# A change to a kernel

A Trainium2 kernel in raw Bass. Each change is traced through the code before it is run; then its result is given, and at the end why.

## The inputs

From the reference program:

~~~python
kernel_name = 'mk_prb_d2_jaxref_r8_2739e7'
~~~

The reference program's inputs, by name, type and shape:

~~~text
L0_attn_hidden_states: float32 [4, 512, 256]
L0_attn_w_qkv: float32 [768, 256]
L0_attn_b_qkv: float32 [768]
L0_attn_w_out: float32 [256, 256]
L0_attn_b_out: float32 [256]
L0_ffn_gate_weight: float32 [16, 256]
L0_ffn_w_gate: float32 [16, 256, 176]
L0_ffn_w_up: float32 [16, 256, 176]
L0_ffn_w_down: float32 [16, 176, 256]
L0_ffn_ws_gate: float32 [256, 352]
L0_ffn_ws_up: float32 [256, 352]
L0_ffn_ws_down: float32 [352, 256]
L1_attn_w_qkv: float32 [384, 256]
L1_attn_b_qkv: float32 [384]
L1_attn_w_out: float32 [256, 256]
L1_attn_b_out: float32 [256]
L1_ffn_W1: float32 [7, 256, 256]
L1_ffn_Wg: float32 [7, 256, 256]
L1_ffn_W2: float32 [7, 256, 256]
L1_ffn_Ws1: float32 [256, 256]
L1_ffn_Wsg: float32 [256, 256]
L1_ffn_Ws2: float32 [256, 256]
L1_ffn_gate_w: float32 [256, 7]
L1_ffn_gate_b: float32 [7]
L1_ffn_biases: float32 [7]
~~~

## The kernel

This version passes the check below. Parts that the changes do not touch are left out, as marked.

~~~python
import concourse.bass as bass
from concourse import mybir
from contextlib import ExitStack
P = 128
B, S, H = 4, 512, 256
T = B * S
TT = T // P
KH = H // P
QT = S // P
E0, TOP0, F0, FS0 = 16, 4, 176, 352
E1, TOP1, F1 = 7, 3, 256
NE, TOP, F = (E0, E1), (TOP0, TOP1), (F0, F1)
NPAIR = tuple(-(-(T * k // P + e - 1) // 2) for e, k in zip(NE, TOP))
PAD = 4 * P
ROWS = tuple(-(-2 * n * P // PAD) * PAD for n in NPAIR)
HX = H + 2
WD = 2 * KH * P + H
WC = 2 * KH * P
WR0 = 2 * 2 * F0 + 2 * H
WE0 = WR0 + 2 * 2 * F0 + H
WE1 = KH * 2 * WD
NCH1 = (E1 + 1) * KH
NFS0, NFS1 = 3, F1 // P
# ... lines 24 to 33 left out
def program(nc, x_in, aw0_in, aw1_in, ws0_in, moe0_in, moe1_in, pad_in, const_in, bias_in, out):
# ... lines 35 to 37 left out
    with ctx:
# ... lines 39 to 43 left out
        SM, M = 4096, 6688
# ... lines 45 to 55 left out
        eid = place("eid", SM + 2368, [P, 80], i32)
# ... lines 57 to 70 left out
        def areas(l, cols):
            e, k = NE[l], TOP[l]
            shapes = {"r8": [TT, 8], "m8": [TT, 8], "i8": [TT, 8], "fi": [TT, k], "oh": [TT, k, e], "mask": [TT, e],
                      "tmp": [TT, k, e], "scan0": [25, e], "scan1": [25, e], "base": [TT, e], "cmpb": [2 * NPAIR[l] * e]}
            return {n: place(f"{n}_{l}", cols[n], [P] + s, u32 if n == "i8" else f32) for n, s in shapes.items()}
# ... lines 76 to 81 left out
        wexp = [place("wexp0", M, [P, E0 * WE0], f32r), place("wexp1", M, [P, E1 * WE1], f32r)]
# ... lines 83 to 89 left out
        two = ((xn0, M + WE0 * E0), (on1, M + 21504))
# ... lines 91 to 99 left out
        yg = [[place(f"yg{l}_{b}", c, [P, TOP[l], QT, H]) for b, c in enumerate(at)] for l, at in
# ... lines 101 to 110 left out
        before, ones = const[:, CF0:CF0 + P], const[:, CF0 + P:CF0 + 2 * P]
# ... lines 112 to 141 left out
        (w0_hi, w0_lo), _ = attention_weights(0, AW0, 3 * H, E0)
        (w1_hi, w1_lo), _ = attention_weights(1, AW1, H + 2 * NG * HD, E1 + 1)
# ... lines 144 to 155 left out
        qs = [tr(S) for _ in range(2)]
        km = [tr(R, S) for _ in range(4)]
# ... lines 158 to 170 left out
        s_dve, s_xb, s_ve, s_rt = sem("s_dve"), sem("s_xb"), sem("s_ve"), sem("s_rt")
# ... lines 172 to 177 left out
        f_gu, f_s, f_h, f_hi, f_lo, f_dn, f_y = (sem(n) for n in ("f_gu", "f_s", "f_h", "f_hi", "f_lo", "f_dn", "f_y"))
        s_out, f_half = sem("s_out"), sem("f_half")
# ... lines 180 to 183 left out
        m_raw, m_whi, m_wlo, m_ps = [sem(f"m_raw{i}") for i in range(4)], sem("m_whi"), sem("m_wlo"), sem("m_ps")
# ... lines 185 to 188 left out
        m_yg, m_fin = [sem(f"m_yg{b}") for b in range(B)], sem("m_fin")
        def pairs(l, n):
            return n + l * NPAIR[0]
        def pairs_by_two(l, step, n):
            return step * (n + l * (NPAIR[0] // 2))
        def blocks_of(l, j):
            return 1 if l == 0 and j == NPAIR[0] - 1 else 2
        def landed(l, i, n):
            before_it = NPAIR[0] // 2 if l else 0
            short = i == (NPAIR[0] - 1) % 2 and n + before_it >= NPAIR[0] // 2
# ... lines 199 to 205 left out
        def scattered(l, n):
            return n + l * 16 * TT * TOP0
        def choices(l, n):
            return 2 * (n + l * TOP0)
        def sums(l, b):
            return b if l == 0 else B - 1 + b
# ... lines 212 to 232 left out
        def expert0(e):
            return wexp[0][:, e * WE0:(e + 1) * WE0]
# ... lines 235 to 249 left out
        def pair_rows(l, j):
            return xg[l][j * 2 * P:(j * 2 + blocks_of(l, j)) * P, :].rearrange("(n p) h -> p n h", p=P)
# ... lines 252 to 254 left out
        def _(sp):
# ... lines 256 to 274 left out
            def load_results(l, b, k):
                r = k * T + b * S
                sp.dma_start(yg[l][b][:, k], yk[l][r:r + S, :].rearrange("(p t) h -> p t h", t=QT)).then_inc(m_yg[b], 16)
            for e in range(9):
                load_expert(e)
            sp.wait_ge(m_scat, scattered(0, 16 * TT * TOP0))
# ... lines 281 to 289 left out
            for i in range(2):
                sp.wait_ge(m_st[i], landed(0, i, NPAIR[0] // 2))
# ... lines 292 to 328 left out
            sp.wait_ge(m_scat, scattered(1, 16 * TT * TOP1))
# ... lines 330 to 333 left out
            for i in range(2):
                sp.wait_ge(m_st[i], landed(1, i, len(range(i, NPAIR[1], 2))))
            for b in range(B):
                for k in range(TOP1):
# ... lines 338 to 345 left out
            sp.wait_ge(s_out, 16 * (B + 1))
        @block.gpsimd
        def _(pool):
            nc.gpsimd.memset(zero[:, 0:1], 0.0).then_inc(s_zero, 1)
            nc.gpsimd.memset(zero[:, 1:2], -0.5).then_inc(s_zero, 1)
            pool.wait_ge(s_zero, 2)
            def high(o, i):
                return nc.gpsimd.tensor_tensor(o, i, zero[:, 0:1].broadcast_to([P, i.shape[1]]), ALU.add)
            def root(layer, b):
                pool.wait_ge(s_ve, layer * B + b + 1)
                nc.gpsimd.tensor_tensor(rs[:, 2, b * QT:(b + 1) * QT], rs[:, 0, b * QT:(b + 1) * QT],
                                        zero[:, 1:2].broadcast_to([P, QT]), ALU.pow).then_inc(s_rt, 1)
            for b in range(B):
                root(0, b)
            def add_bias(layer, t):
                nc.gpsimd.tensor_tensor(x[:, t, :], x[:, t, :], bo[layer], ALU.add).then_inc(s_xb, 1)
            def dispatch(l, n):
                k, t = n // TT, n % TT
                if n == 0:
                    pool.wait_ge(m_slot, layers(l, 1))
                    pool.wait_ge(m_init, 2 * 16)
                    pool.wait_ge(s_xn, (l + 1) * TT)
                if t == 0:
                    if k:
                        pool.wait_ge(m_scat, scattered(l, 16 * TT * k))
                    def column(n):
                        return xn[l][:, :, H + n:H + n + 1].rearrange("p t o -> p (t o)")
                    nc.gpsimd.tensor_tensor(column(0), token, choice[:, k:k + 1].broadcast_to([P, TT]), ALU.add).then_inc(m_dc, 1)
                    high(column(1), wk[l][:].rearrange("p (t k) -> p t k", k=TOP[l])[:, :, k]).then_inc(m_dc, 1)
                    pool.wait_ge(m_dc, choices(l, k + 1))
                at = t * TOP[l] + k
                nc.gpsimd.indirect_dma_start(xg[l], bass.IndirectOffsetOnAxis(ap=slot[l][:, at:at + 1], axis=0),
                                             xn[l][:, t, :], None).then_inc(m_scat, 16)
            def results(l, j):
                pool.wait_ge(m_ix, pairs(l, j + 1))
                pool.wait_ge(m_y, pairs(l, j + 1))
                for i in range(blocks_of(l, j)):
                    nc.gpsimd.indirect_dma_start(yk[l], bass.IndirectOffsetOnAxis(ap=dest[:, j % 8, i:i + 1], axis=0),
                                                 yb[l][:, j % 2, i, :], None).then_inc(m_st[j % 2], 16)
            def low_down(e):
                w, r = expert0(e), stage0[:, e % 3, :]
                pool.wait_ge(w_hi, e + 1)
                down = slice(WR0 - H, WR0)
                nc.gpsimd.tensor_tensor(w[:, down], r[:, down], w[:, down].bitcast(f32), ALU.subtract)
            def low_rest(e):
                w, r = expert0(e), stage0[:, e % 3, :]
                nc.gpsimd.tensor_tensor(w[:, WR0:WE0], r[:, 0:WE0 - WR0], w[:, 0:WE0 - WR0].bitcast(f32),
                                        ALU.subtract).then_inc(w_pool, 1)
# ... lines 394 to 402 stand in the diff
                                        ALU.subtract).then_inc(m_wsl, 1)
            pool.wait_ge(s_c, 32)
            first_piece = {6: 0, 22: 1, 34: 2, 46: 3, 56: 4}
            second_piece = {12: 0, 28: 1, 40: 2, 51: 3, 60: 4}
            for n in range(TT * TOP0):
                if n in first_piece:
                    low_down(first_piece[n])
                if n in second_piece:
                    low_rest(second_piece[n])
                dispatch(0, n)
            low_expert(9)
            low_expert(10)
            more = {0: (11,)}
            for j in range(NPAIR[0]):
                results(0, j)
                for e in more.get(j, ()):
                    low_expert(e)
                if j == 2:
                    pool.wait_ge(a_y, B + 1)
                if 2 <= j < 2 + TT:
                    add_bias(0, j - 2)
                if j == 18:
                    for i, c in enumerate((slice(0, AWA), slice(AWA, AW1))):
                        pool.wait_ge(s_wh, 2 + i)
                        nc.gpsimd.tensor_tensor(awr[1][:, AW1 + c.start:AW1 + c.stop], raw1[i][:],
                                                awr[1][:, c].bitcast(f32), ALU.subtract).then_inc(s_split, 1)
            for b in range(B):
                root(1, b)
            for b in range(B):
                for g in range(NG):
                    pool.wait_ge(b_mt, b * NG + g + 1)
                    u = b * NG + g - 12
                    if 0 <= u < TT:
                        for i in range(TOP1):
                            dispatch(1, u * TOP1 + i)
            for j in range(NPAIR[1]):
                results(1, j)
                if j == 2:
# ... lines 441 to 448 stand in the diff
                nc.tensor.matmul(o, w_hi, x_hi, start=first, stop=False)
                nc.tensor.matmul(o, w_hi, x_lo, start=False, stop=False)
                return nc.tensor.matmul(o, w_lo, x_hi, start=False, stop=last)
            def tokens_t(layer, b):
                pe.wait_ge(s_xn, layer * TT + (b + 1) * QT)
                for k in range(KH):
                    for t in range(QT):
                        ins = nc.tensor.transpose(psum[:, xt_bank(layer, b, k), t * P:(t + 1) * P],
                                                  xn[layer][:, b * QT + t, k * P:(k + 1) * P], ident)
                    ins.then_inc(s_xnT, 1)
            def logits(layer, b, o):
                gate_hi, gate_lo = (w0_hi[2], w0_lo[2]) if layer == 0 else (w1_hi[2], w1_lo[2])
                tok = slice(b * S, (b + 1) * S)
                for k in range(KH):
                    ins = mm3(o, gate_hi[k], gate_lo[k], xt_hi[layer][:, k, tok], xt_lo[layer][:, k, tok], k == 0, k == KH - 1)
                ins.then_inc(s_lg, 1)
            def logits_by_token(layer):
                pe.wait_ge(s_lt, (layer + 1) * B)
                for b in range(B):
                    for t in range(QT):
                        ins = nc.tensor.transpose(psum[:, 4 + b, t * P:(t + 1) * P], lt[layer][:, b, t * P:(t + 1) * P],
                                                  ident)
                ins.then_inc(s_lx, 1)
            def to_tokens(bank, y_hi, y_lo, w_hi, w_lo, first, last):
                for t in range(QT):
                    tok = slice(t * P, (t + 1) * P)
                    ins = mm3(psum[:, bank + t // 2, (t % 2) * H:(t % 2 + 1) * H], y_hi[:, tok], y_lo[:, tok],
                              w_hi, w_lo, first and t % 2 == 0, last and t % 2 == 1)
                return ins
            def prefix(l, o):
                pe.wait_ge(m_mask, layers(l, 1))
                m, n = rt[l]["mask"][:].rearrange("p t e -> p (t e)"), TT * NE[l]
                nc.tensor.matmul(o[:, 0:n], before, m, start=True, stop=True)
                nc.tensor.matmul(o[:, 256:256 + n], ones, m, start=True, stop=True).then_inc(m_pre, 1)
            def shared_up(l, j, nf):
                k, f = j // nf, j % nf
                if j >= 2:
                    pe.wait_ge(f_h, tiles(l, j - 1))
                tok = slice(k * S, (k + 1) * S)
                for c in range(2):
                    for i in range(KH):
                        col = slice((c * KH + i) * P, (c * KH + i + 1) * P)
                        ins = mm3(psum[:, 2 * c + j % 2, :], w_shared[l][f][:, 0, col], w_shared[l][f][:, 1, col],
                                  xt_hi[l][:, i, tok], xt_lo[l][:, i, tok], i == 0, i == KH - 1)
                ins.then_inc(f_gu, 1)
            def shared_down(l, j, nf):
                k, f = j // nf, j % nf
# ... lines 496 to 500 left out
            def pair_t(l, j):
# ... lines 502 to 504 left out
                for i in range(blocks_of(l, j)):
# ... lines 506 to 509 left out
            def pair_up(l, j, off):
# ... lines 511 to 513 left out
                    pe.wait_ge(m_h, pairs(l, j - 1))
                for i in range(blocks_of(l, j)):
                    o = psum[:, 2 * (j % 2) + i, 0:width]
                    for c in range(KH):
                        at = (c * width, WR0 + c * width) if l == 0 else (2 * c * WD, (2 * c + 1) * WD)
                        hi, lo = (wexp[l][:, bass.ds(off[i] + a, width)] for a in at)
                        nc.tensor.matmul(o, xbh[l][:, j % 2, i * KH + c, :], hi, start=c == 0, stop=False)
                        nc.tensor.matmul(o, xbh[l][:, j % 2, i * KH + c, :], lo, start=False, stop=False)
                        ins = nc.tensor.matmul(o, xbl[l][:, j % 2, i * KH + c, :], hi, start=False, stop=c == KH - 1)
                ins.then_inc(m_u, 1)
            def hidden_t(l, j):
                pe.wait_ge(m_h, pairs(l, j + 1))
                if j >= 1:
                    pe.wait_ge(m_hl, pairs(l, j))
                for i in range(blocks_of(l, j)):
                    for c in range(KH):
                        ins = nc.tensor.transpose(psum[:, 5, (i * KH + c) * P:(i * KH + c + 1) * P],
                                                  hb[l][:, i, c * P:(c + 1) * P], ident)
                ins.then_inc(m_th, 1)
            def pair_down(l, j, off):
                pe.wait_ge(m_hl, pairs(l, j + 1))
                if j >= 2:
                    pe.wait_ge(m_y, pairs(l, j - 1))
                last = blocks_of(l, j) - 1
                for i in range(last + 1):
                    o = psum[:, 6 + j % 2, i * H:(i + 1) * H]
                    hi, lo = ([q[l][:, j % 2, i * KH + c, :] for c in range(KH)] for q in (hbh, hbl))
                    if l == 0:
                        w = [wexp[0][:, bass.ds(off[i] + a, H)] for a in (WR0 - 2 * H, WE0 - H, WR0 - H)]
                        nc.tensor.matmul(o, hi[0], w[0], start=i == 0, stop=False)
                        nc.tensor.matmul(o, hi[0], w[1], start=False, stop=False)
                        nc.tensor.matmul(o, lo[0], w[0], start=False, stop=False)
                        nc.tensor.matmul(o, hi[1], w[2], start=False, stop=False)
                        ins = nc.tensor.matmul(o, lo[1], w[2], start=False, stop=i == last)
                    else:
                        for c in range(KH):
                            w = [wexp[1][:, bass.ds(off[i] + ((2 * c + q) * WD + 2 * F1), H)] for q in range(2)]
                            nc.tensor.matmul(o, hi[c], w[0], start=i == 0 and c == 0, stop=False)
                            nc.tensor.matmul(o, hi[c], w[1], start=False, stop=False)
                            ins = nc.tensor.matmul(o, lo[c], w[0], start=False, stop=i == last and c == KH - 1)
                ins.then_inc(m_d, 1)
            def experts_ready(l, j):
                for e in (2 * j, 2 * j + 1):
                    if e < NE[l]:
                        if l == 0:
                            low_ready(pe, e)
                        else:
# ... lines 561 to 575 stand in the diff
                        pair_up(l, j, offs[j])
                    if 0 <= j - 1 < NPAIR[l]:
                        hidden_t(l, j - 1)
                    if j >= 2:
                        if j == 2:
                            banks_free(6)
                        if j == NPAIR[l] + 1:
                            before_last()
                        pair_down(l, j - 2, offs[j - 2])
            pe.wait_ge(s_c, 32)
            for b in range(B):
                tokens_t(0, b)
            def project0(n0, n1, b1, o0):
                for n in range(n0, n1):
                    for i in range(KH):
                        ins = mm3(psum[:, o0 + n - n0, :], w0_hi[0][:, i, n * P:(n + 1) * P], w0_lo[0][:, i, n * P:(n + 1) * P],
                                  xt_hi[0][:, i, bass.ts(b1, S)], xt_lo[0][:, i, bass.ts(b1, S)], i == 0, i == KH - 1)
                    ins.then_inc(a_pj, 1)
            def values_by_key0(b1):
                for t in range(QT):
                    for c in range(KH):
                        ins = nc.tensor.transpose(psum[:, 6 + t // 2, (t % 2) * H + c * P:(t % 2) * H + (c + 1) * P],
                                                  vt[:, c, t * P:(t + 1) * P], ident)
                    if t % 2:
                        ins.then_inc(a_vx, 1)
            def attention0(b, last):
                pe.wait_ge(a_lo, b * 4 + 4)
                for t in range(QT):
                    if t == 2:
                        pe.wait_ge(a_y, b + 1)
                    for i in range(KH):
                        q = slice(t * P, (t + 1) * P)
                        ins = mm3(psum[:, t, :], qk_hi[:, i, q], qk_lo[:, i, q], qk_hi[:, 2 + i, :],
                                  qk_lo[:, 2 + i, :], i == 0, i == KH - 1)
                    ins.then_inc(a_sc, 1)
                pe.wait_ge(a_vl, b * 2 + 2)
                if not last:
                    project0(0, 4, b + 1, 4)
                for t in range(QT):
                    pe.wait_ge(a_p, b * QT + (t + 1))
                    if not last:
                        pe.wait_ge(a_lo, b * 4 + (5 + t))
                    for c in range(QT):
                        ins = nc.tensor.transpose(psum[:, 4 + t, c * P:(c + 1) * P], prob[:, t, c * P:(c + 1) * P], ident)
                    ins.then_inc(a_pt, 1)
                if not last:
                    project0(4, 6, b + 1, 2)
# ... lines 623 to 666 left out
            pe.wait_ge(m_y, pairs(0, NPAIR[0]))
# ... lines 668 to 759 left out
            def sum_results(b, bank):
                pe.wait_ge(m_yg[b], 16 * TOP0)
                for c in range(2):
                    for k in range(1, TOP0):
                        ins = nc.tensor.matmul(psum[:, bank + c, :], ident, yg[0][b][:, k, 2 * c:2 * c + 2, :],
                                               start=(k == 1), stop=(k == TOP0 - 1))
                ins.then_inc(m_ps, 1)
# ... lines 767 to 820 left out
            def first_shared():
                pe.wait_ge(m_wlo, NCH1)
                pe.wait_ge(m_h, pairs(1, NPAIR[1]))
                shared_up(1, 0, NFS1)
            routed(1, after_outputs, first_shared)
            shared_up(1, 1, NFS1)
            pe.wait_ge(m_y, pairs(1, NPAIR[1]))
            for j in range(B * NFS1):
                if j + 2 < B * NFS1:
                    shared_up(1, j + 2, NFS1)
                shared_down(1, j, NFS1)
        @block.scalar
        def _(act):
# ... lines 834 to 856 left out
            def high_expert(e):
                w, r = expert0(e), stage0[:, e % 3, :]
                act.wait_ge(w_raw[e % 3], 16 * (e // 3 + 1))
                copy(w[:, 0:WR0 - H], r[:, 0:WR0 - H])
                nc.scalar.activation(w[:, WR0 - H:WR0], r[:, WR0 - H:WR0], ACT.Identity, scale=upper).then_inc(w_hi, 1)
            def pair_high(l, j):
# ... lines 863 to 865 left out
                n = blocks_of(l, j) * H
                copy(xbh[l][:, j % 2].rearrange("p c t -> p (c t)")[:, 0:n], psum[:, 4, 0:n]).then_inc(m_xh, 1)
            def pair_silu(l, j):
# ... lines 869 to 871 left out
                nb = blocks_of(l, j)
                nc.scalar.activation(sgb[l][:, 0:nb, 0:F[l]], psum[:, 2 * (j % 2):2 * (j % 2) + nb, 0:F[l]],
                                     ACT.Silu).then_inc(m_sg, 1)
            def hidden_high(l, j):
# ... lines 876 to 878 left out
                n = blocks_of(l, j) * H
                copy(hbh[l][:, j % 2].rearrange("p c t -> p (c t)")[:, 0:n], psum[:, 5, 0:n]).then_inc(m_hh, 1)
            def pair_out(l, j):
# ... lines 882 to 885 left out
                for i in range(blocks_of(l, j)):
                    ins = nc.scalar.activation(yb[l][:, j % 2, i, :], psum[:, 6 + j % 2, i * H:(i + 1) * H], ACT.Identity,
                                               scale=share[:, j % 8, i:i + 1])
                ins.then_inc(m_y, 1)
            def load_pair(l, j):
                act.wait_ge(m_ix, pairs(l, j - 1))
                act.dma_start(xb[l][:, j % 2, 0:blocks_of(l, j)], pair_rows(l, j)).then_inc(m_xb[j % 2], 16)
            def routed(l, weights):
                pair_high(l, 0)
                load_pair(l, 2)
                for j in range(NPAIR[l] + 2):
                    if j + 1 < NPAIR[l]:
                        pair_high(l, j + 1)
                        if j + 3 < NPAIR[l]:
                            load_pair(l, j + 3)
                    if j < NPAIR[l]:
                        pair_silu(l, j)
                    if 0 <= j - 1 < NPAIR[l]:
                        hidden_high(l, j - 1)
                    if j >= 2:
                        pair_out(l, j - 2)
                    weights(j)
            for b in range(B):
                normalised(0, b)
                if b >= 1:
                    high_parts(0, b - 1)
                if b == 2:
                    act.wait_ge(s_raw, 16)
                    copy(awr[0][:, 0:AW0], raw0[:]).then_inc(s_wh, 1)
            def projections(b1, o0):
                for n in range(4):
                    act.wait_ge(a_pj, b1 * 6 + (n + 1))
                    nc.scalar.activation(qk_hi[:, n, :], psum[:, o0 + n, :], ACT.Identity, bias=bq0[:, n:n + 1]).then_inc(a_hi, 1)
            def values_projected(b1, o0):
                for n in (4, 5):
                    act.wait_ge(a_pj, b1 * 6 + (n + 1))
                    nc.scalar.activation(vt[:, n - 4, :], psum[:, o0 + n - 4, :], ACT.Identity, bias=bq0[:, n:n + 1]).then_inc(a_vt, 1)
            def values_by_key0(b1):
                for c in range(2):
                    act.wait_ge(a_vx, b1 * 2 + (c + 1))
                    copy(v_hi[:, 2 * c:2 * c + 2, :], psum[:, 6 + c, :].rearrange("p (t h) -> p t h", h=H)).then_inc(a_vh, 1)
            def attention0(b, last):
                for t in range(QT):
                    act.wait_ge(a_n, b * QT + (t + 1))
                    nc.scalar.activation(prob[:, t, :], psum[:, t, :], ACT.Exp, scale=1.0 / 16.0, bias=sm[:, 1, t:t + 1],
                                         accum_out=sm[:, 2, t:t + 1]).then_inc(a_e, 1)
                if not last:
                    projections(b + 1, 4)
                for t in range(QT):
                    act.wait_ge(a_pt, b * QT + (t + 1))
# ... lines 936 to 941 stand in the diff
                if not last:
                    values_by_key0(b + 1)
            high_parts(0, B - 1)
            act.wait_ge(m_ws, 16)
            for f in range(NFS0):
                copy(w_shared[0][f][:, 0, :], ws_raw[:, f, :]).then_inc(m_wsh, 1)
            for b in range(B):
                logits(0, b, psum[:, 2 * b, :])
            gating_exp(E0, 1, TT)
            shared(0, NFS0)
            act.wait_ge(s_c, 32)
            projections(0, 0)
            values_projected(0, 4)
            values_by_key0(0)
            act.wait_ge(m_wsl, NFS0)
            high_expert(0)
            for b in range(B - 1):
                attention0(b, False)
                if b < 2:
                    high_expert(2 * b + 1)
# ... lines 962 to 968 stand in the diff
            act.wait_ge(a_o, B)
            act.wait_ge(m_scat, scattered(0, 16 * TT * TOP0))
            def more_experts(j):
                for e in {0: (9, 10), 1: (11,), 2: (12,), 3: (13,), 4: (14,), 5: (15,)}.get(j, ()):
                    high_expert(e)
                if j == 20:
                    act.wait_ge(s_raw, 3 * 16)
                    for i, c in enumerate((slice(0, AWA), slice(AWA, AW1))):
                        copy(awr[1][:, c], raw1[i][:]).then_inc(s_wh, 1)
            routed(0, more_experts)
            act.wait_ge(s_split, SPLIT_A1)
            for i in range(2):
                act.wait_ge(m_st[i], landed(0, i, NPAIR[0] // 2))
            for b in range(B):
                for k in (2, 3):
                    r = k * T + b * S
                    act.dma_start(yg[0][b][:, k], yk[0][r:r + S, :].rearrange("(p t) h -> p t h", t=QT)).then_inc(m_yg[b], 16)
            for n in range(2):
                copy(qs[n], zero[:, 0:1].broadcast_to([P, S])).then_inc(b_km, 1)
            for n in range(4):
                copy(km[n], max_rows.unsqueeze(2).broadcast_to([P, R, S])).then_inc(b_km, 1)
            def compact(n, b1, o, at):
                act.wait_ge(b_pj, b1 * 3 + (at + 1))
                if not (isinstance(b1, int) and b1 == 0):
                    if n < 2:
                        act.wait_ge(b_qd, b1 * (NG * 16) - (1 - n) * (NG // 2) * 16)
                    else:
                        act.wait_ge(b_kd, b1 * (NG * R * 16))
                if n < 2:
                    for i in range(2):
                        ins = nc.scalar.activation(qc[:, n, i, :], o, ACT.Identity, bias=bq1[:, n:n + 1])
                    ins.then_inc(b_hi, 1)
                else:
                    nc.scalar.activation(kv[:], o, ACT.Identity, bias=bq1[:, 2:3]).then_inc(b_kv, 1)
                    for i in (0, 2):
                        ins = nc.scalar.activation(kc[:, i, :], o, ACT.Identity, bias=bq1[:, 2:3])
                    ins.then_inc(b_hi, 1)
            def outputs(b, g):
                act.wait_ge(b_pv, b * (NG * QT) + (g + 1) * QT)
                n = (b * NG + g) // 2
                if n:
                    act.wait_ge(b_ox, n)
                copy(ot[:], psum[:, 7, :]).then_inc(b_ot, 1)
            def stage(b, s, last):
                back, following = s >= 1, not last and s >= 1
                for t in range(QT):
                    if isinstance(b, int) and (b, s, t) == (0, 2, 1):
# ... lines 1016 to 1060 left out
            act.wait_ge(m_scat, scattered(1, 16 * TT * TOP1))
# ... lines 1062 to 1072 left out
            shared(1, NFS1)
# ... lines 1074 to 1077 left out
        def _(dve):
# ... lines 1079 to 1084 left out
            def moments(layer, b):
# ... lines 1086 to 1092 left out
                v.tensor_scalar(rs[:, 0, tiles], mv[:, tiles, 1], EPS, None, ALU.add).then_inc(s_ve, 1)
            def root(layer, b):
# ... lines 1095 to 1099 left out
                then(v.tensor_scalar(t1, t1, -0.5, 1.5, ALU.mult, ALU.add))
# ... lines 1101 to 1109 left out
            def take_logits(layer, ne):
# ... lines 1111 to 1114 left out
                else:
                    v.tensor_tensor(lg[:, :, 0:ne], logits, gate_b.unsqueeze(1).broadcast_to([P, TT, ne]),
                                    ALU.add).then_inc(s_lc, 1)
                dve.wait_ge(s_lc, layer + 1)
            def add_to_tokens(tiles, bank):
                return v.tensor_tensor(x[:, tiles, :], x[:, tiles, :],
                                       psum[:, bank:bank + 2, :].rearrange("p c (t h) -> p (c t) h", h=H), ALU.add)
# ... lines 1122 to 1127 left out
            def exponents(l):
                e = NE[l]
# ... lines 1130 to 1132 left out
            def mask_steps(l):
                e, k, q = NE[l], TOP[l], rt[l]
# ... lines 1135 to 1148 left out
                if l == 1:
                    note(v.tensor_tensor(r8[:, :, 0:e], p, route_b.unsqueeze(1).broadcast_to([P, TT, e]), ALU.add))
# ... lines 1151 to 1170 left out
            def place_totals(l, o):
                e, q = NE[l], rt[l]
# ... lines 1173 to 1179 left out
            def slot_steps(l):
                e, k, q, nb = NE[l], TOP[l], rt[l], 2 * NPAIR[l]
# ... lines 1182 to 1186 left out
                for n, d in enumerate((1, 2, 4, 8)):
                    a, c = scan[n % 2], scan[(n + 1) % 2]
                    note(v.tensor_tensor(c[:, 8:25, :], a[:, 8:25, :], a[:, 8 - d:25 - d, :], ALU.add))
# ... lines 1190 to 1207 left out
                note(v.tensor_tensor(base[:], base[:], scan[0][:, 8:24, :], ALU.add))
                yield
                noted()
                note(v.scalar_tensor_tensor(out=base[:], in0=first_block.unsqueeze(1).broadcast_to([P, TT, e]),
                                            scalar=float(P), in1=base[:], op0=ALU.mult, op1=ALU.add))
# ... lines 1213 to 1247 left out
                v.tensor_scalar(eid[0:1, 0:nb], small[0:1, 0:nb], -1.0, float((WE0, WE1)[l]),
                                ALU.add, ALU.mult).then_inc(m_slot, 1)
                dve.wait_ge(m_slot, layers(l, 1))
                yield
            def shared(l, nf, between):
                def add_shared(k):
# ... lines 1254 to 1258 left out
                    for c, done_half in enumerate((f_half, f_y)):
                        half = x[:, k * QT + 2 * c:k * QT + 2 * c + 2, :]
                        v.tensor_tensor(half, half, psum[:, 6 + c, :].rearrange("p (t h) -> p t h", h=H),
                                        ALU.add).then_inc(done_half, 1)
# ... lines 1263 to 1273 left out
            def pair_index(l, j):
                dve.wait_ge(m_xb[j % 2], pairs_by_two(l, 16, j // 2 + 1))
                if j >= 8:
                    dve.wait_ge(m_st[j % 2], landed(l, j % 2, j // 2 - 3))
                nb = blocks_of(l, j)
                v.tensor_copy(dest[:, j % 8, 0:nb], xb[l][:, j % 2, 0:nb, H:H + 1].rearrange("p n o -> p (n o)"))
                v.tensor_copy(share[:, j % 8, 0:nb], xb[l][:, j % 2, 0:nb, H + 1:HX].rearrange("p n o -> p (n o)")).then_inc(m_ix, 1)
            def pair_low(l, j):
                dve.wait_ge(m_xh, pairs(l, j + 1))
                n = blocks_of(l, j) * H
                v.tensor_tensor(xbl[l][:, j % 2].rearrange("p c t -> p (c t)")[:, 0:n], psum[:, 4, 0:n],
                                xbh[l][:, j % 2].rearrange("p c t -> p (c t)")[:, 0:n].bitcast(f32), ALU.subtract).then_inc(m_xl, 1)
            def pair_hidden(l, j):
                dve.wait_ge(m_sg, pairs(l, j + 1))
                if j >= 1:
                    dve.wait_ge(m_th, pairs(l, j))
                nb = blocks_of(l, j)
                g = psum[:, 2 * (j % 2):2 * (j % 2) + nb, :]
                if l == 0:
                    v.tensor_tensor(hb[0][:, 0:nb, 192:192 + F0 - P], sgb[0][:, 0:nb, P:F0], g[:, :, F0 + P:2 * F0], ALU.mult)
                v.tensor_tensor(hb[l][:, 0:nb, 0:F[l]], sgb[l][:, 0:nb, 0:F[l]], g[:, :, F[l]:2 * F[l]], ALU.mult).then_inc(m_h, 1)
            def hidden_low(l, j):
                dve.wait_ge(m_hh, pairs(l, j + 1))
                n = blocks_of(l, j) * H
                v.tensor_tensor(hbl[l][:, j % 2].rearrange("p c t -> p (c t)")[:, 0:n], psum[:, 5, 0:n],
                                hbh[l][:, j % 2].rearrange("p c t -> p (c t)")[:, 0:n].bitcast(f32), ALU.subtract).then_inc(m_hl, 1)
            def routed(l, weights):
                pair_index(l, 0)
                pair_low(l, 0)
                for j in range(NPAIR[l] + 1):
                    if j + 1 < NPAIR[l]:
                        pair_index(l, j + 1)
                        pair_low(l, j + 1)
                    if j < NPAIR[l]:
                        pair_hidden(l, j)
                    if j >= 1:
                        hidden_low(l, j - 1)
                    weights(j)
            def combine0(b, bank):
                dve.wait_ge(f_y, batches(0, b + 1))
                dve.wait_ge(s_xb, TT)
                dve.wait_ge(m_yg[b], 16 * TOP0)
                tiles = slice(b * QT, (b + 1) * QT)
                for k in range(1 if b else TOP0):
                    noted()
                    note(v.tensor_tensor(x[:, tiles, :], x[:, tiles, :], yg[0][b][:, k], ALU.add))
                if b:
                    dve.wait_ge(m_ps, sums(0, b))
                    noted()
# ... lines 1323 to 1337 stand in the diff
                for n in range(4):
                    dve.wait_ge(a_hi, b1 * 4 + (n + 1))
                    v.scalar_tensor_tensor(out=qk_lo[:, n, :], in0=psum[:, o0 + n, :], scalar=bq0[:, n:n + 1],
                                           in1=qk_hi[:, n, :].bitcast(f32), op0=ALU.add, op1=ALU.subtract).then_inc(a_lo, 1)
                    between(n)
            for b in range(B):
                dve.wait_ge(s_x[b], 16)
                moments(0, b)
                if b >= 1:
                    root(0, b - 1)
            low_parts(0, 0)
            root(0, B - 1)
            low_parts(0, 1)
            dve.wait_ge(s_wh, 1)
            v.tensor_tensor(awr[0][:, AW0:2 * AW0], raw0[:], awr[0][:, 0:AW0].bitcast(f32),
                            ALU.subtract).then_inc(s_split, 1)
            low_parts(0, 2)
            low_parts(0, B - 1)
            take_logits(0, E0)
            exponents(0)
            to_mask, to_slots = mask_steps(0), slot_steps(0)
            def routing0(j, half):
                if j < 6:
                    for _ in range(4):
                        next(to_mask, None)
                if j == 7 and half == 0:
                    place_totals(0, psum[:, 4, :])
                if (7, 0) <= (j, half) <= (9, 0):
                    for _ in range(3):
                        next(to_slots, None)
                if (j, half) == (B * NFS0 - 1, 1):
                    next(to_slots, None)
            shared(0, NFS0, routing0)
            next(to_slots, None)
            dve.wait_ge(f_y, batches(0, B))
            dve.wait_ge(s_c, 32)
            projections(0, 0, lambda n: next(to_slots, None) if n == 1 else None)
            for _ in to_slots:
                pass
            def values_by_key0(b1):
                for c in range(2):
                    dve.wait_ge(a_vh, b1 * 2 + (c + 1))
                    v.tensor_tensor(v_lo[:, 2 * c:2 * c + 2, :], psum[:, 6 + c, :].rearrange("p (t h) -> p t h", h=H),
                                    v_hi[:, 2 * c:2 * c + 2, :].bitcast(f32), ALU.subtract).then_inc(a_vl, 1)
            def attention0(b, last):
                for t in range(QT):
                    dve.wait_ge(a_sc, b * QT + (t + 1))
# ... lines 1385 to 1411 left out
            def low_expert(e):
# ... lines 1413 to 1416 left out
                v.tensor_tensor(w[:, WR0:WE0], r[:, 0:WE0 - WR0], w[:, 0:WE0 - WR0].bitcast(f32),
# ... lines 1418 to 1422 left out
            dve.wait_ge(m_scat, scattered(0, 16 * TT * TOP0))
# ... lines 1424 to 1444 left out
            def compact(n, b1, o, at):
                dve.wait_ge(b_hi, b1 * 3 + (at + 1))
                if n < 2:
                    v.scalar_tensor_tensor(out=qc[:, n, 2, :], in0=o, scalar=bq1[:, n:n + 1],
                                           in1=qc[:, n, 0, :].bitcast(f32), op0=ALU.add, op1=ALU.subtract).then_inc(b_lo, 1)
# ... lines 1450 to 1468 left out
            def stage(b, s, last, early={}):
# ... lines 1470 to 1472 left out
                for i in range(QT * R):
# ... lines 1474 to 1481 left out
                    if i == turn["maxima"] + 1 and s >= 1:
                        dve.wait_ge(b_mt, b * NG + s)
                        v.tensor_tensor(qm[(s - 1) % 2], ring["maxima", b * NG + s - 1], qs[(s - 1) % 2].bitcast(f32),
                                        ALU.add).then_inc(b_qm, 1)
# ... lines 1486 to 1509 left out
            to_mask1, to_slots1 = mask_steps(1), slot_steps(1)
            stage(0, 0, False, {1: lambda: low_parts(1, 1), 2: lambda: combine0(2, 6), 3: lambda: moments(1, 2),
                                4: lambda: root(1, 2),
                                6: lambda: combine0(3, 4), 7: lambda: moments(1, 3), 8: lambda: root(1, 3),
                                9: lambda: compact(1, 0, psum[:, 3, :], 2), 10: lambda: low_parts(1, 2),
                                13: lambda: low_parts(1, 3), 14: lambda: values_by_key(0, psum[:, 3, :])})
            take_logits(1, E1)
            exponents(1)
            for s in range(1, NG + 2):
                stage(0, s, False)
            for _ in to_slots1:
                pass
                pass
            for b in range(1, B - 1):
                for s in range(2, NG + 2):
                    stage(b, s, False)
            for s in range(2, NG + 1):
                stage(B - 1, s, True)
            normalise(B - 1, NG - 1)
            dve.wait_ge(m_scat, scattered(1, 16 * TT * TOP1))
            for n in range(2 * B):
                dve.wait_ge(b_nh, n + 1)
                b, k = n // KH, n % KH
                v.tensor_tensor(on_lo[:, k, b * S:(b + 1) * S], psum[:, n, :], on_hi[:, k, b * S:(b + 1) * S].bitcast(f32),
                                ALU.subtract).then_inc(b_nl, 1)
            def low_chunk(n):
                w_high, w_low = chunk(n)
                dve.wait_ge(m_whi, n + 1)
                v.tensor_tensor(w_low, stage1[:, n % 4, :], w_high.bitcast(f32), ALU.subtract).then_inc(m_wlo, 1)
            for b in range(B):
                low_chunk(2 * b)
                low_chunk(2 * b + 1)
                dve.wait_ge(b_o, b + 1)
                add_to_tokens(slice(b * QT, (b + 1) * QT), 2 * b).then_inc(b_y, 1)
            dve.wait_ge(b_y, B)
            low_chunk(8)
            low_chunk(9)
            def more_weights(j):
                for n in (2 * j + 10, 2 * j + 11):
                    if n < NCH1:
                        low_chunk(n)
            routed(1, more_weights)
            dve.wait_ge(s_xb, 2 * TT)
            def all_results():
                for b in range(B):
                    for _ in combine1(b):
                        yield
                    v.memset(rs[:, 7, b:b + 1], 0.0).then_inc(m_fin, 1)
# ... lines 1558 to 1564 stand in the diff
                pass
def kernel(**inputs):
    import numpy as np
    import concourse.bacc as bacc
    from concourse.bass_utils import run_bass_kernel_spmd
    a = {k: np.ascontiguousarray(v) for k, v in inputs.items()}
    zeros = lambda *s: np.zeros(s, np.float32)
    def halves(w):
        return w.reshape(KH, P, -1).transpose(1, 0, 2).reshape(P, -1)
    def columns(vec):
        return vec.reshape(-1, P).T
    aw0 = np.concatenate([halves(a["L0_ffn_gate_weight"].T), halves(a["L0_attn_w_qkv"].T),
                          halves(a["L0_attn_w_out"].T)], 1)
    gate1 = np.concatenate([a["L1_ffn_gate_w"], zeros(H, 1)], 1)
    aw1 = np.concatenate([halves(gate1), halves(a["L1_attn_w_qkv"].T), halves(a["L1_attn_w_out"].T)], 1)
    def shared(gate, up, down):
        n = gate.shape[1]
        pad = -n % P
        gate, up = (np.concatenate([w, zeros(H, pad)], 1) for w in (gate, up))
        down = np.concatenate([down, zeros(pad, H)], 0)
        return np.concatenate([np.concatenate([halves(gate[:, f:f + P]), halves(up[:, f:f + P]), down[f:f + P]], 1)
                               for f in range(0, n + pad, P)], 0)
    ws0 = shared(a["L0_ffn_ws_gate"], a["L0_ffn_ws_up"], a["L0_ffn_ws_down"])
    moe0 = zeros(E0, P, WR0)
    gate_up = np.concatenate([a["L0_ffn_w_gate"], a["L0_ffn_w_up"]], 2)
    for c in range(KH):
        moe0[:, :, c * 2 * F0:(c + 1) * 2 * F0] = gate_up[:, c * P:(c + 1) * P, :]
    moe0[:, :, WR0 - 2 * H:WR0 - H] = a["L0_ffn_w_down"][:, 0:P, :]
    for r in (0, 64):
        moe0[:, r:r + F0 - P, WR0 - H:WR0] = a["L0_ffn_w_down"][:, P:F0, :]
    moe0 = moe0.reshape(E0 * P, WR0)
    pad = zeros(2 * PAD, HX)
    for l in range(2):
        pad[l * PAD:(l + 1) * PAD, H] = TOP[l] * T + np.arange(PAD)
    experts1 = np.concatenate([a["L1_ffn_W1"], a["L1_ffn_Wg"], a["L1_ffn_W2"]], 2).reshape(E1 * KH * P, WD)
    shared1 = shared(a["L1_ffn_Ws1"], a["L1_ffn_Wsg"], a["L1_ffn_Ws2"])
    moe1 = np.concatenate([experts1, shared1], 0)
    const = zeros(P, CF)
    const[:, 0:P] = np.eye(P, dtype=np.float32)
    for r in range(R):
        const[26 * R - 2 * (R - r):26 * R - 2 * (R - r) + 2, CF0 - R + r] = 1.0
    const[:, CF0:CF0 + P] = np.triu(np.ones((P, P), np.float32), 1)
    const[:, CF0 + P:CF0 + 2 * P] = 1.0
    const[:, CF0 + 2 * P:CF0 + 2 * P + 16] = np.arange(16)
    const[:, CF0 + 2 * P + 16:CF0 + 2 * P + 96] = np.arange(80)
    const[:, CF0 + 2 * P + 96:CF0 + 2 * P + 96 + NJ] = np.arange(NJ) * P
    const[:, CF0 + 2 * P + 96] = -1.0
# ... lines 1612 to 1634 left out
~~~

## The check

Each version is built for the chip and then run in the instruction-level simulator with its race detector on. The run must end, and the outputs must be finite and agree with the reference within bounds. A version can fail by a data race, a semaphore race, a deadlock, NaN or inf, wrong values, a read of memory that it has not written, or a refusal by the build. The simulator fills memory that was never written with NaN and refuses most reads of bytes that still belong to an earlier tile. The race detector takes semaphore waits and drains, with what follows from them, as order. Queue order serves between TensorE's matmuls and transposes, except in the row-tile case below; on another engine it does not order a compute instruction's write after an earlier compute instruction's read, whatever the distance. It also counts as data races, when nothing orders them, two engines on one PSUM bank and 32-partition quadrant, reads included; two matmuls from different row tiles of one tiling mode into one bank and quadrant; and two Pool instructions in which different Q7 cores both read or both write the same 16 partitions, the cores being counted from each operand's start partition. A wait on an engine's compute instruction covers its earlier compute instructions. Most reads of SBUF or PSUM bytes last written under another tensor's name are refused, padding included.

## Change 1, to the kernel above

~~~diff
--- before.py
+++ after.py
@@ -394,9 +394,6 @@
             def low_expert(e):
                 low_down(e)
                 low_rest(e)
-            def add_results(b):
-                pool.wait_ge(m_yg[b], 16 * (TOP0 + TOP1))
-                nc.gpsimd.tensor_tensor(yg[1][b][:, 1], yg[1][b][:, 1], yg[1][b][:, 2], ALU.add).then_inc(m_ps, 1)
             for f in range(NFS0):
                 pool.wait_ge(m_wsh, f + 1)
                 nc.gpsimd.tensor_tensor(w_shared[0][f][:, 1, :], ws_raw[:, f, :], w_shared[0][f][:, 0, :].bitcast(f32),
@@ -441,8 +438,6 @@
                     pool.wait_ge(b_y, B)
                 if 2 <= j < 2 + TT:
                     add_bias(1, j - 2)
-            for b in range(B):
-                add_results(b)
         @block.tensor
         def _(pe):
             def mm3(o, w_hi, w_lo, x_hi, x_lo, first, last):
@@ -561,15 +556,19 @@
                             pe.wait_ge(m_wlo, KH * (e + 1))
             def routed(l, banks_free, before_last=lambda: None):
                 offs = {}
+                def load_offsets(j):
+                    offs[j] = [pe.value_load(eid[0:1, 2 * j + i:2 * j + i + 1], min_val=0,
+                                             max_val=(NE[l] - 1) * (WE0, WE1)[l]) for i in range(blocks_of(l, j))]
                 for j in range(NPAIR[l] + 2):
                     if j == 0:
+                        load_offsets(0)
                         banks_free(4)
                         pair_t(l, 0)
                     if j + 1 < NPAIR[l]:
                         pair_t(l, j + 1)
                     if j < NPAIR[l]:
-                        offs[j] = [pe.value_load(eid[0:1, 2 * j + i:2 * j + i + 1], min_val=0,
-                                                 max_val=(NE[l] - 1) * (WE0, WE1)[l]) for i in range(blocks_of(l, j))]
+                        if j + 1 < NPAIR[l]:
+                            load_offsets(j + 1)
                         experts_ready(l, j)
                         if j < 2:
                             banks_free(2 * j)
@@ -936,6 +935,8 @@
                     copy(p_hi[:, :, t * P:(t + 1) * P], psum[:, 4 + t, :].rearrange("p (c q) -> p c q", q=P)).then_inc(a_ph, 1)
                 if not last:
                     values_projected(b + 1, 2)
+                else:
+                    high_expert(6)
                 for c in range(KH):
                     act.wait_ge(a_cx, b * 2 + (c + 1))
                     copy(c_hi[:, c, :], psum[:, c, :]).then_inc(a_ch, 1)
@@ -962,7 +963,6 @@
                     high_expert(2 * b + 2)
             act.wait_ge(a_pj, 6 * B)
             high_expert(5)
-            high_expert(6)
             attention0(B - 1, True)
             high_expert(7)
             high_expert(8)
@@ -1323,15 +1323,13 @@
                     note(add_to_tokens(tiles, bank))
                 noted()
             def combine1(b):
-                if b < 2:
+                if b < B - 1:
                     dve.wait_ge(f_y, batches(1, b + 1))
                 dve.wait_ge(m_yg[b], 16 * (TOP0 + TOP1))
-                for k in range(2):
-                    if k:
-                        dve.wait_ge(m_ps, sums(1, b + 1))
+                for k in range(TOP1):
                     noted()
                     note(v.tensor_tensor(x[:, b * QT:(b + 1) * QT, :], x[:, b * QT:(b + 1) * QT, :], yg[1][b][:, k], ALU.add))
-                    if k == 0:
+                    if k < TOP1 - 1:
                         yield
                 noted()
             def projections(b1, o0, between=lambda n: None):
@@ -1558,7 +1556,7 @@
                     yield
             to_tokens = all_results()
             def add_results(j, half):
-                if j >= 3:
+                for _ in range(2 if j == B * NFS1 - 1 else 1 if j >= 3 else 0):
                     next(to_tokens, None)
             shared(1, NFS1, add_results)
             for _ in to_tokens:
~~~

### Trace

1. The hunks in order.
 - Pool: `add_results(b)` and its final loop go. They waited on `m_yg`, added `yg[1][b][:, 2]` into `[:, 1]` and raised `m_ps`.
 - PE `routed`: the `value_load`s of `eid` move into `load_offsets`. Pair 0 loads before `banks_free(4)`, and pair j+1 loads in trip j.
 - ACT: `high_expert(6)` moves from before `attention0(B - 1, True)` to its inside, after the `p_hi` copies and before `c_hi`. It touches `stage0` slot 0, `wexp[0]` columns 6*2176 on, `w_raw[0]` and `w_hi`.
 - DVE `combine1`: the `f_y` wait covers b < 3, was b < 2; three adds instead of two; no `m_ps` wait; two inner yields.
 - DVE `add_results(j, half)`: one step from j = 3, two steps at j = 7.

2. Does a wait on the removed `m_ps` increments survive? `sums(1, b + 1)` was waited on in `combine1` and that line goes with the producer. `sums(0, b)` = b stays in `combine0`, fed by the PE's `ins.then_inc(m_ps, 1)` in `sum_results`. No printed wait needs more than the PE gives. The Pool's last printed work is now `add_bias(1, ...)`, with s_xb still raised.

3. Are the three DVE adds fed? `combine1` waits `m_yg[b]` ≥ 16 * 7 = 112. Layer 0 gives 64 and the SP's three `load_results(1, b, k)` give 48, so the wait is met only when all seven loads have fully landed. `yg[1][b]` is `[P, 3, QT, H]`, so k = 0..2 fits, and each add is [P, 4, 256] against [P, 4, 256] in SBUF. The Pool no longer writes slot 1, so the sum x + y0 + y1 + y2 is complete with no double count. Both of a DVE add's inputs start at partition 0, as the Trainium skill's page on the Vector engine wants for two SBUF inputs.

4. Is x ordered on the DVE between the adds? The Trainium skill (VectorE) says program order does not make a same-engine read-after-write safe. Each k begins with `noted()` and ends with `note(...)`, and a `noted()` follows the last k, before the memset raises `m_fin`. Work of `shared` that falls between two steps does not remove that wait. The chain k0, k1, k2, memset is ordered.

5. Step schedule. The generator now has three steps per batch: after k = 0, after k = 1, after the memset. Twelve in all. Calls:
 - j = 3: b0k0, b0k1.
 - j = 4: b0k2 with memset, b1k0.
 - j = 5: b1k1, b1k2.
 - j = 6: b2k0, b2k1.
 - j = 7, half 0: b2k2, b3k0; half 1: b3k1, b3k2.
 That is 2+2+2+2+4 = 12, so the final drain loop has nothing left but the generator's end.

6. Can the new `f_y` wait for b = 2 hang the DVE? It waits `f_y` ≥ `batches(1, 3)`, which the DVE itself raises in `add_shared(2)`; the call sites in `shared` are left out. The passing version bounds them: it had two steps per batch, so b1k0 was step 3, at j = 4 half 0, and it waited on `batches(1, 2)`. Since it passed, `add_shared(1)` comes before half 0 of j = 4. With NFS1 = 2, batch 2 lies two tiles later, so `add_shared(2)` comes before half 0 of j = 6. The new b2k0 is exactly j = 6 half 0. The b1k0 step is now j = 4 half 1, later than it was. No self-wait, given that the loop treats batches alike.

7. Is that wait needed, and is b = 3 safe without one? Formerly b = 2 ran at j = 5, ahead of its `add_shared`. Now it runs after, so x tiles of batch 2 are read after the DVE wrote them, and the wait closes that. For b = 3, tile 7 is its last; its down product needs the DVE's part of tile 7, and by the same two-tile period `add_shared(3)` would fall at j = 8, after the loop. The adds for b = 3 end at j = 7 half 1 with `noted()`, so `add_shared(3)` finds x settled. `m_fin` reaches 4 before the last `f_half` and `f_y`, as it did before, so the stores (left out) meet counts in the same order for batch 3; for batch 2, `m_fin` now comes after `f_y` and covers it.

8. Is `eid` written and ordered before the earlier `load_offsets(0)`? Layer 0: the DVE writes `eid` with `.then_inc(m_slot, 1)`, then itself waits `m_slot`. The loop `for _ in to_slots: pass` ends before any DVE `values_by_key0`. The PE's `attention0` waits `pe.wait_ge(a_vl, b * 2 + 2)`, raised only there. So the PE already has an order after the `eid` write by the time layer 0's `routed` begins, without `pair_t`'s wait.

9. Layer 1: `for _ in to_slots1` ends before DVE stages of b ≥ 1 and before `b_nl`. The PE must take DVE results of those stages, and `on_lo` under `b_nl` for the output products, before its expert phase; the PE lines are left out, but `first_shared` and `after_outputs` place `routed(1, ...)` behind the attention. The old layer-0 offsets are read earlier than before, so the DVE's rewrite of `eid` is no closer.

10. Offsets by index: NPAIR = 40 and 27. Trip 0 loads pairs 0 and 1, trip 20 loads 21, trip 38 loads 39 with `blocks_of` = 1 (column 78), trip 39 loads none. `pair_up(j)` uses `offs[j]`, loaded a trip before; `pair_down` uses `offs[j - 2]`. Live values rise from three pairs to four, eight registers. The Trainium skill does not say how many registers a sequencer has; eight is a modest number.

11. ACT order of `w_hi`: 0, 1, 2, 3, 4, 5, then 6 inside the last attention, then 7 and 8. Count after 6 is 7, as `low_down`'s `e + 1` form expects. The `a_pj` wait still stands earlier on ACT, so the region of expert 6 is as free as before.

12. Can the moved `high_expert(6)` close a cycle? It waits `w_raw[0]` ≥ 48. The load into slot 0 needs `low_rest(3)`, on the Pool at n = 51, whose `w_hi` ≥ 4 is met after b = 1. The Pool's `dispatch` waits only on DMA counts, early DVE and ACT counts and its own `m_dc`. Nothing there needs `a_ch`. The Pool's later `low_expert(9)` needs `w_hi` ≥ 10, raised after the attention.

13. The other reader is the DVE's low half of expert 6, whose call is left out. `low_expert` is defined after the DVE's `attention0`, and just a few lines before the `m_scat` wait, which does not say where the calls fall. Had the call for expert 6 come before the last attention, ACT would wait on `a_n` while the DVE waited on `w_hi`: a hang. The printed lines do not show which it is.

14. Weighing: no printed fault stands. The riskiest new access is b2k0 reading x after `add_shared(2)`, closed by `if b < B - 1: dve.wait_ge(f_y, batches(1, b + 1))`. The remaining doubts are a hang through the unseen DVE order for expert 6 and, less, registers. The forecast is a pass.

Verdict before the run: it passes the check (chance of passing: 83 in 100).

### Result

The version passed the check.

## Why change 1 passed

A near version failed with a data race:

~~~text
RaceCondition: Single-core race (core 0)
READ(x_49) without proper synchronization with prior op WRITE(x_49) which is DVE instruction #1544, but this READ is only synchronized with DVE instructions through #1543.
Prior Instruction I-20829 : DVE TensorTensor wait:S[f_dn]>=20 out=[dt.float32@x_49_set+3072:[[4096, 128], [1, 512]]] in=[dt.float32@x_49_set+3072:[[4096, 128], [1, 512]], dt.float32@psum_set+3072:[[4096, 128], [1, 512]]] op=AluOpType.add  update:S[f_half]++1
[cut]
~~~

From that version to this one:

~~~diff
--- before.py
+++ after.py
@@ -1557,5 +1557,5 @@
             to_tokens = all_results()
             def add_results(j, half):
-                if j >= 3:
+                for _ in range(2 if j == B * NFS1 - 1 else 1 if j >= 3 else 0):
                     next(to_tokens, None)
             shared(1, NFS1, add_results)
~~~

The riskiest place is batch 3 in `combine1`. With `if b < B - 1` it has no `f_y` wait, so its three adds to `x` must finish before the DVE itself adds either half of the shared output to those tiles in `add_shared(3)`.

Each batch takes three generator steps, twelve in all. `range(2 if j == B * NFS1 - 1 else 1 if j >= 3 else 0)` gives 2 at each of j = 3 to 6 and 4 at j = 7, which is 12. Batch 3 therefore ends inside the loop, with `noted()`.

The near version's `if j >= 3:` gives only 10. Batch 3's k = 1 and k = 2 adds then run in `for _ in to_tokens`, after `shared`. Its message names the write: `x` at 3072 is tile 12, the first half of batch 3; `f_dn` at 20 is layer 0's 12 tiles plus layer 1's 8; `update:S[f_half]++1` marks `add_shared(3)`. The reader is cut off; likely it is the k = 1 add, which waits for neither `f_half` nor `f_y`.

The rule is the message's, that the read lacks synchronization with that write. The Trainium skill's VectorE page agrees: a same-engine read-after-write is not made safe by program order. For batches 0 to 2 the `f_y` wait closes this.

On a chip. No chip run of this version is shown, and a pass in the simulator leaves that open.

The trace in hindsight. The forecast was right. Steps 5 and 7 decided it: twelve steps fit the calls, and batch 3 ends before `add_shared(3)`, which the near version's `f_dn` value of 20 supports.

Step 2 is false in "The Pool's last printed work is now `add_bias(1, ...)`": that runs for j = 2 to 17, and `results(1, j)` goes on to j = 26. Nothing hangs on it. Step 14 put the most risk on b2k0, but the near version, which has the same `f_y` wait there, failed at batch 3.

Steps 6, 7, 9 and 13 rested on left-out lines: the `add_shared` call sites, PE order before layer 1's `routed`, and the DVE's turn for expert 6. The pass settles, for the simulator, the doubts over a hang at expert 6 and over registers in step 10.

To carry over. When a change alters how many steps a generator takes, recount steps against calls, and check whether any left for the drain loop then read what the same VectorE queue has just written without a wait.
